# A change to a kernel

A Trainium2 kernel in Tile for eight cores. Each change is traced through the code before it is run; then its result is given, and at the end why.

## The reference

~~~python
import numpy as np
import jax
import jax.numpy as jnp
def _softmax(x, axis=-1):
    return jax.nn.softmax(x, axis=axis)
def _gelu(x):
    return jax.nn.gelu(x, approximate=True)
def _silu(x):
    return jax.nn.silu(x)
def _sigmoid(x):
    return jax.nn.sigmoid(x)
def _layernorm(x, axis=-1, eps=1e-5):
    m = jnp.mean(x, axis=axis, keepdims=True)
    v = jnp.var(x, axis=axis, keepdims=True)
    return (x - m) / jnp.sqrt(v + eps)
def _scatter_add(tgt, idx, src, axis=0):
    return tgt.at[idx].add(src)
def _segment_sum(src, seg, n):
    return jax.ops.segment_sum(src, seg, n)
kernel_name = 'mk_conv_seq_d1_conv_nchw512_a78a9c'
def setup_float32(seed: int = 0):
    np.random.seed(seed)
    _w = jnp.asarray
    def _rec_inputs():
        import jax
        import jax.numpy as jnp
        _gk = jax.random.key(0)
        x = -0.000125 + 0.9999 * jax.random.normal(jax.random.fold_in(_gk, 1), (4, 512, 128, 128), jnp.float32)
        return x
    x = _rec_inputs()
    def _L0_conv_setup():
        import jax, jax.numpy as jnp
        import numpy as np
        B, C, H, W = (4, 512, 128, 128)
        CQ = C // 8
        key = jax.random.key(0)
        ks = jax.random.split(key, 8)
        s = 0.05
        return {'x': jax.random.normal(ks[0], (B, C, H, W), jnp.float32), 'Wq': jax.random.normal(ks[1], (CQ, C), jnp.float32) * s, 'bq': jax.random.normal(ks[2], (CQ,), jnp.float32) * s, 'Wk': jax.random.normal(ks[3], (CQ, C), jnp.float32) * s, 'bk': jax.random.normal(ks[4], (CQ,), jnp.float32) * s, 'Wv': jax.random.normal(ks[5], (C, C), jnp.float32) * s, 'bv': jax.random.normal(ks[6], (C,), jnp.float32) * s, 'gamma': jax.random.uniform(ks[7], (1,), jnp.float32)}
    _L0_conv_all = _L0_conv_setup()
    _L0_conv_in = {k: v for k, v in _L0_conv_all.items() if k in ('Wq', 'bq', 'Wk', 'bk', 'Wv', 'bv', 'gamma', )}
    del _L0_conv_all
    return {
        "x": x,
        "L0_conv_Wq": _L0_conv_in["Wq"],
        "L0_conv_bq": _L0_conv_in["bq"],
        "L0_conv_Wk": _L0_conv_in["Wk"],
        "L0_conv_bk": _L0_conv_in["bk"],
        "L0_conv_Wv": _L0_conv_in["Wv"],
        "L0_conv_bv": _L0_conv_in["bv"],
        "L0_conv_gamma": _L0_conv_in["gamma"],
    }
def reference_float32(x, L0_conv_Wq, L0_conv_bq, L0_conv_Wk, L0_conv_bk, L0_conv_Wv, L0_conv_bv, L0_conv_gamma):
    import jax
    import jax.numpy as jnp
    def _L0_conv_ref(x, Wq, bq, Wk, bk, Wv, bv, gamma):
        import jax, jax.numpy as jnp
        import numpy as np
        B, C, H, W = (4, 512, 128, 128)
        CQ = C // 8
        q = jnp.einsum('oc,bchw->bohw', Wq, x) + bq[None, :, None, None]
        k = jnp.einsum('oc,bchw->bohw', Wk, x) + bk[None, :, None, None]
        v = jnp.einsum('oc,bchw->bohw', Wv, x) + bv[None, :, None, None]
        h = x.shape[2]
        energy_H = jnp.einsum('bchw,bciw->bhwi', q, k)
        diag = jnp.eye(h, dtype=bool)[:, None, :]
        energy_H = jnp.where(diag, -jnp.inf, energy_H)
        energy_W = jnp.einsum('bchw,bchj->bhwj', q, k)
        attn = jax.nn.softmax(jnp.concatenate([energy_H, energy_W], axis=-1), axis=-1)
        attn_H, attn_W = (attn[..., :h], attn[..., h:])
        out = jnp.einsum('bciw,bhwi->bchw', v, attn_H)
        out = out + jnp.einsum('bchj,bhwj->bchw', v, attn_W)
        return gamma[0] * out + x
    def _gn(v, G=32, eps=1e-5):
        B_, C_, H_, W_ = v.shape
        g = v.reshape(B_, G, C_ // G, H_, W_)
        m = jnp.mean(g, axis=(2, 3, 4), keepdims=True)
        s = jnp.var(g, axis=(2, 3, 4), keepdims=True)
        return ((g - m) / jnp.sqrt(s + eps)).reshape(v.shape)
    def _ln_c(v, eps=1e-6):
        m = jnp.mean(v, axis=1, keepdims=True)
        s = jnp.var(v, axis=1, keepdims=True)
        return (v - m) / jnp.sqrt(s + eps)
    def _ln_t(v, eps=1e-5):
        m = jnp.mean(v, axis=-1, keepdims=True)
        s = jnp.var(v, axis=-1, keepdims=True)
        return (v - m) / jnp.sqrt(s + eps)
    def _to_tokens(v):
        B_, C_, H_, W_ = v.shape
        return v.reshape(B_, C_, H_ * W_).transpose(0, 2, 1)
    def _from_tokens(t, like):
        B_, C_, H_, W_ = like.shape
        return t.transpose(0, 2, 1).reshape(B_, C_, H_, W_)
    x = _L0_conv_ref(x, L0_conv_Wq, L0_conv_bq, L0_conv_Wk, L0_conv_bk, L0_conv_Wv, L0_conv_bv, L0_conv_gamma)
    return x
_drawn_inputs = setup_float32
def setup_float32(seed=0):
    import zlib
    import numpy as np
    out = dict(_drawn_inputs(seed))
    spreads = {}
    factors = {}
    for name, (base, spread) in spreads.items():
        noise = np.random.default_rng([zlib.crc32(name.encode()), seed]).standard_normal(out[name].shape)
        drawn = base * np.exp(spread * noise) if base else spread * noise
        out[name] = jnp.asarray(drawn.astype(out[name].dtype))
    for name, factor in factors.items():
        out[name] = (out[name] * factor).astype(out[name].dtype)
    return out
def setup_inputs():
    return {k: jnp.asarray(v).astype(jnp.bfloat16) for k, v in setup_float32(0).items()}
def reference(**inputs):
    out = reference_float32(**{k: v.astype(jnp.float32) for k, v in inputs.items()})
    return jax.tree.map(lambda v: v.astype(jnp.bfloat16), out)
~~~

## The kernel

This version passes the check below.

~~~python
import concourse.bass as bass
from concourse import mybir
from concourse.libnrt import logical_to_physical_core_id, get_dma_mask_from_physical, PhysicalAddress
from concourse.masks import make_identity
BF = mybir.dt.bfloat16
F32 = mybir.dt.float32
ACTF = mybir.ActivationFunctionType
ALU = mybir.AluOpType
AX = mybir.AxisListType
GROUPS = [list(range(8))]
def input_shard_spec():
    return {"x": (None, None, ("core_a", "core_b", "hbm"), None)}
def kernel(tc, ins, outs):
    nc = tc.nc
    x, out = ins["x"], outs[0]
    pid = nc.sync.partition_id()
    P = 128
    def gather(land, z, stream):
        with tc.collective(replica_groups=GROUPS, shared_outs=[land[:]], sems=1,
                           stream=stream, alternate_barrier_sems=True) as cc:
            for arm in tc.SwitchCoreId([mybir.EngineType.Pool], n=256):
                r = arm.logical % 8
                me = arm.pa.phys
                def phys(s):
                    return logical_to_physical_core_id(arm.logical - r + s, arm.node_id_4) % 128
                if r == 0:
                    cc.wait_entry_barrier(synchronizes=[])
                    n = sum(get_dma_mask_from_physical(phys(s), me).bit_count() for s in range(1, 8))
                    cc.wait_inc(cc.sems[0], n, acquire=[land[:]])
                else:
                    pa = PhysicalAddress.from_phys(phys(0))
                    cc.remote_dma(land[:, r - 1], z[:], remote_sem=cc.sems[0], pid=pa.pnc, routing_id=pa.rid,
                                  dma_engine_mask=get_dma_mask_from_physical(me, phys(0)))
    def alltoall(dst, src, pattern, stream="x"):
        with tc.collective(replica_groups=GROUPS, shared_outs=[dst], sems=1, stream=stream) as cc:
            inc = cc.remote_dma_broadcast_einops(dst, src, remote_sem=cc.sems[0], rearrange=pattern)
            cc.wait_inc(cc.sems[0], inc, acquire=[dst])
    with (
        tc.sbuf_pool(name="const", bufs=1) as cp,
        tc.sbuf_pool(name="xp", bufs=2) as xp,
        tc.sbuf_pool(name="vp", bufs=2) as vp,
        tc.sbuf_pool(name="single", bufs=1) as sp,
        tc.sbuf_pool(name="small", bufs=2) as mp,
        tc.sbuf_pool(name="work", bufs=2) as wp,
        tc.sbuf_pool(name="land", bufs=2) as lp,
        tc.psum_pool(name="big", bufs=4) as pb,
        tc.psum_pool(name="pe", bufs=2) as pe,
        tc.psum_pool(name="pt", bufs=2) as pt,
    ):
        xt = {}
        def load_x(b):
            t = xp.tile([P, 4, 2048], BF, name="xs")
            for k in range(4):
                nc.sync.dma_start(out=t[:, k], in_=x[b, k * P:(k + 1) * P].rearrange("p h w -> p (h w)"))
            xt[b] = t
        ident = cp.tile([P, P], BF, name="ident")
        make_identity(nc, ident[:])
        negid = cp.tile([P, P], BF, name="negid")
        nc.vector.tensor_scalar_mul(negid[:], ident[:], -1e30)
        wqkT = cp.tile([P, 4, P], BF, name="wqkT")
        wvT = cp.tile([P, 4, 512], BF, name="wvT")
        bqk = cp.tile([P, 1], F32, name="bqk")
        gam = cp.tile([P, 1], F32, name="gam")
        gbv = cp.tile([P, 4], F32, name="gbv")
        with tc.sbuf_pool(name="wl", bufs=1) as wl:
            wqk = wl.tile([P, 512], BF, name="wqk")
            wv = wl.tile([P, 4, 512], BF, name="wv")
            bqkb = wl.tile([P, 1], BF, name="bqkb")
            gamb = wl.tile([P, 1], BF, name="gamb")
            bvb = wl.tile([P, 4], BF, name="bvb")
            nc.scalar.dma_start(out=wqk[0:64], in_=ins["L0_conv_Wq"][:, :])
            nc.scalar.dma_start(out=wqk[64:128], in_=ins["L0_conv_Wk"][:, :])
            load_x(0)
            nc.scalar.dma_start(out=wv[:], in_=ins["L0_conv_Wv"].rearrange("(m p) c -> p m c", p=P))
            with nc.allow_non_contiguous_dma(reason="small"):
                nc.scalar.dma_start(out=bqkb[0:64], in_=ins["L0_conv_bq"].rearrange("(p o) -> p o", o=1))
                nc.scalar.dma_start(out=bqkb[64:128], in_=ins["L0_conv_bk"].rearrange("(p o) -> p o", o=1))
                nc.scalar.dma_start(out=bvb[:], in_=ins["L0_conv_bv"].rearrange("(m p) -> p m", p=P))
                nc.scalar.dma_start(out=gamb[:], in_=ins["L0_conv_gamma"].rearrange("(p o) -> p o", o=1).broadcast_to([P, 1]))
            nc.vector.tensor_copy(bqk[:], bqkb[:])
            nc.vector.tensor_copy(gam[:], gamb[:])
            nc.vector.tensor_scalar(gbv[:], bvb[:], gam[:], None, op0=ALU.mult)
            tq = pt.tile([P, 4, P], BF, name="tps")
            for k in range(4):
                nc.tensor.transpose(tq[:, k], wqk[:, k * P:(k + 1) * P], ident[:])
            nc.vector.tensor_copy(wqkT[:], tq[:])
            for k in range(4):
                tv = pt.tile([P, 4, P], BF, name="tps")
                for m in range(4):
                    nc.tensor.transpose(tv[:, m], wv[:, m, k * P:(k + 1) * P], ident[:])
                nc.vector.tensor_copy(wvT[:, k].rearrange("p (m c) -> p m c", m=4), tv[:])
        for b in range(4):
            xs = xt[b]
            if b + 1 < 4:
                load_x(b + 1)
            qrow = sp.tile([64, 2048], BF, name="qrow")
            qks = sp.tile([64, 2, 8, 16, 16], BF, name="qks")
            qkc = sp.tile([64, 2, 8, 16, 16], BF, name="qkc")
            for g in range(4):
                ps = pb.tile([P, 512], F32, name="big")
                for k in range(4):
                    nc.tensor.matmul(ps[:], wqkT[:, k], xs[:, k, g * 512:(g + 1) * 512], start=(k == 0), stop=(k == 3))
                nc.vector.tensor_scalar(qrow[:, g * 512:(g + 1) * 512], ps[0:64], bqk[0:64], None, op0=ALU.add)
                for t in range(2):
                    nc.vector.tensor_scalar(
                        qks[:, t, :, :, g * 4:(g + 1) * 4].rearrange("p s w h -> p h s w"),
                        ps[64 * t:64 * t + 64].rearrange("p (h s w) -> p h s w", h=4, s=8),
                        bqk[64 * t:64 * t + 64], None, op0=ALU.add)
            alltoall(qkc[:].rearrange("p t r w h -> p t (r w h)"), qks[:].rearrange("p t r w h -> p t (r w h)"),
                     "R p t (S e) -> S p t (R e)")
            vrow = vp.tile([P, 16, 512], BF, name="vrow")
            for h in range(16):
                ps = pb.tile([P, 512], F32, name="big")
                for k in range(4):
                    nc.tensor.matmul(ps[:], xs[:, k, h * P:(h + 1) * P], wvT[:, k], start=(k == 0), stop=(k == 3))
                nc.scalar.activation(vrow[:, h], ps[:], ACTF.Copy, scale=gam[:])
            vo = sp.tile([P, 16, 516], BF, name="vo")
            alltoall(vo[:, :, 0:512], vrow[:], "R (S w) h c -> S (R h) w c")
            prow = sp.tile([P, 16, P], BF, name="prow")
            nmw = mp.tile([P, 16], F32, name="nmw")
            lw = mp.tile([P, 16], F32, name="lw")
            for g in range(4):
                e = pe.tile([P, 4, P], F32, name="e")
                for i in range(4):
                    h = 4 * g + i
                    kr = qks[:, 1, :, :, h].rearrange("p s w -> p (s w)")
                    nc.tensor.matmul(e[:, i], qrow[:, h * P:(h + 1) * P], kr, start=True, stop=True)
                nc.vector.tensor_reduce(nmw[:, 4 * g:4 * g + 4], e[:], axis=AX.X, op=ALU.max, negate=True)
                for i in range(4):
                    h = 4 * g + i
                    nc.scalar.activation(prow[:, h], e[:, i], ACTF.Exp, bias=nmw[:, h:h + 1], accum_out=lw[:, h:h + 1])
            nc.vector.memset(vo[:, :, 515:516], 0.0)
            lh = mp.tile([P, 16], F32, name="lh")
            for g in range(4):
                qcg = wp.tile([64, 4, 8, 16], BF, name="qcg")
                nc.vector.tensor_copy(qcg[:], qkc[:, 0, :, 4 * g:4 * g + 4, :].rearrange("p r w h -> p w r h"))
                e = pe.tile([P, 4, P], F32, name="e")
                nc.tensor.matmul(e[:], negid[:], ident[:].unsqueeze(1).broadcast_to([P, 4, P]), start=True, stop=False)
                for i in range(4):
                    w = 4 * g + i
                    nc.tensor.matmul(e[:, i], qcg[:, i].rearrange("p r h -> p (r h)"), qkc[:, 1, :, w, :], start=False, stop=(i == 3))
                nc.vector.tensor_reduce(vo[:, 4 * g:4 * g + 4, 512], e[:], axis=AX.X, op=ALU.max, negate=True)
                pc = wp.tile([P, 4, P], BF, name="pc")
                for i in range(4):
                    w = 4 * g + i
                    nc.scalar.activation(pc[:, i], e[:, i], ACTF.Exp, bias=vo[:, w, 512:513], accum_out=lh[:, w:w + 1])
                tp = pt.tile([P, 4, P], BF, name="tps")
                for i in range(4):
                    nc.tensor.transpose(tp[:, i], pc[:, i], ident[:])
                pct = wp.tile([P, 4, P], BF, name="pct")
                nc.vector.tensor_copy(pct[:], tp[:])
                for i in range(4):
                    w = 4 * g + i
                    ps = pb.tile([P, 512], F32, name="big")
                    nc.tensor.matmul(ps[:], pct[:, i], vo[:, w, 0:512], start=True, stop=True)
                    if i % 2:
                        nc.scalar.copy(vo[:, w, 0:512], ps[:])
                    else:
                        nc.vector.tensor_copy(vo[:, w, 0:512], ps[:])
            nc.vector.tensor_copy(vo[:, :, 513], lh[:])
            nc.vector.tensor_tensor(vo[:, :, 514], lh[:], vo[:, :, 513], op=ALU.subtract)
            ohr = sp.tile([P, 16, 516], BF, name="ohr")
            alltoall(ohr[:], vo[:], "R (S h) w c -> S (R w) h c")
            nmr = ohr[:, :, 512]
            lhr = mp.tile([P, 16], F32, name="lhr")
            nc.vector.tensor_tensor(lhr[:], ohr[:, :, 513], ohr[:, :, 514], op=ALU.add)
            nm = mp.tile([P, 16], F32, name="nm")
            ab = mp.tile([P, 2, 16], F32, name="ab")
            den = mp.tile([P, 2, 16], F32, name="den")
            rl = mp.tile([P, 16], F32, name="rl")
            nc.vector.tensor_tensor(nm[:], nmr, nmw[:], op=ALU.min)
            nc.vector.tensor_tensor(ab[:, 0], nm[:], nmr, op=ALU.subtract)
            nc.vector.tensor_tensor(ab[:, 1], nm[:], nmw[:], op=ALU.subtract)
            nc.scalar.activation(ab[:], ab[:], ACTF.Exp)
            nc.vector.tensor_tensor(den[:, 0], ab[:, 0], lhr[:], op=ALU.mult)
            nc.vector.tensor_tensor(den[:, 1], ab[:, 1], lw[:], op=ALU.mult)
            nc.vector.tensor_tensor(rl[:], den[:, 0], den[:, 1], op=ALU.add)
            nc.vector.reciprocal(rl[:], rl[:])
            nc.vector.tensor_tensor(ab[:], ab[:], rl[:].unsqueeze(1).broadcast_to([P, 2, 16]), op=ALU.mult)
            for g in range(4):
                dg = wp.tile([P, 4, P], BF, name="dg")
                tp = pt.tile([P, 4, P], BF, name="tps")
                for i in range(4):
                    h = 4 * g + i
                    nc.vector.tensor_scalar(dg[:, i], ident[:], ab[:, 0, h:h + 1], None, op0=ALU.mult)
                    nc.vector.tensor_scalar(prow[:, h], prow[:, h], ab[:, 1, h:h + 1], None, op0=ALU.mult)
                    nc.tensor.transpose(tp[:, i], prow[:, h], ident[:])
                pwt = wp.tile([P, 4, P], BF, name="pwt")
                nc.scalar.copy(pwt[:], tp[:])
                z = wp.tile([P, 4, 512], BF, name="z")
                for m in range(4):
                    ps = pb.tile([P, 512], F32, name="big")
                    for i in range(4):
                        h = 4 * g + i
                        nc.tensor.matmul(ps[:, i * P:(i + 1) * P], vrow[:, h, m * P:(m + 1) * P], pwt[:, i], start=True, stop=False)
                        nc.tensor.matmul(ps[:, i * P:(i + 1) * P], ohr[:, h, m * P:(m + 1) * P], dg[:, i], start=False, stop=True)
                    nc.vector.scalar_tensor_tensor(z[:, m], ps[:], gbv[:, m:m + 1], xs[:, m, g * 512:(g + 1) * 512], op0=ALU.add, op1=ALU.add)
                land = lp.tile([P, 7, 4, 512], BF, name="land")
                gather(land, z, f"z{g % 2}")
                for r in range(8):
                    ov = out[b].rearrange("(k p) h w -> p k (h w)", p=P)
                    src = z[:] if r == 0 else land[:, r - 1]
                    nc.sync.dma_start(out=ov[:, :, r * 2048 + g * 512:r * 2048 + (g + 1) * 512], in_=src,
                                      cond=(pid == 0), cond_hint=True)
~~~

## The check

Each version is built for the chip and then run in the instruction-level simulator with its race detector on. The run must end, and the outputs must be finite and agree with the reference within bounds. A version can fail by a data race, a semaphore race, a deadlock, NaN or inf, wrong values, a read of memory that it has not written, or a refusal by the build. The simulator fills memory that was never written with NaN and refuses most reads of bytes that still belong to an earlier tile. Tile gives a tile its slot at its first write; tiles of one tag take their slots in the order in which the code first writes them, while other ready work may be reordered; a deadlock over slots is found when the kernel is built.

## Change 1, to the kernel above

~~~diff
--- before.py
+++ after.py
@@ -1,4 +1,3 @@
-import concourse.bass as bass
 from concourse import mybir
 from concourse.libnrt import logical_to_physical_core_id, get_dma_mask_from_physical, PhysicalAddress
 from concourse.masks import make_identity
@@ -8,15 +7,15 @@
 ALU = mybir.AluOpType
 AX = mybir.AxisListType
 GROUPS = [list(range(8))]
+P = 128
 def input_shard_spec():
     return {"x": (None, None, ("core_a", "core_b", "hbm"), None)}
 def kernel(tc, ins, outs):
     nc = tc.nc
     x, out = ins["x"], outs[0]
     pid = nc.sync.partition_id()
-    P = 128
     def gather(land, z, stream):
-        with tc.collective(replica_groups=GROUPS, shared_outs=[land[:]], sems=1,
+        with tc.collective(replica_groups=GROUPS, shared_outs=[land], sems=1,
                            stream=stream, alternate_barrier_sems=True) as cc:
             for arm in tc.SwitchCoreId([mybir.EngineType.Pool], n=256):
                 r = arm.logical % 8
@@ -26,19 +25,22 @@
                 if r == 0:
                     cc.wait_entry_barrier(synchronizes=[])
                     n = sum(get_dma_mask_from_physical(phys(s), me).bit_count() for s in range(1, 8))
-                    cc.wait_inc(cc.sems[0], n, acquire=[land[:]])
+                    cc.wait_inc(cc.sems[0], n, acquire=[land])
                 else:
                     pa = PhysicalAddress.from_phys(phys(0))
-                    cc.remote_dma(land[:, r - 1], z[:], remote_sem=cc.sems[0], pid=pa.pnc, routing_id=pa.rid,
+                    cc.remote_dma(land[:, r - 1], z, remote_sem=cc.sems[0], pid=pa.pnc, routing_id=pa.rid,
                                   dma_engine_mask=get_dma_mask_from_physical(me, phys(0)))
-    def alltoall(dst, src, pattern, stream="x"):
-        with tc.collective(replica_groups=GROUPS, shared_outs=[dst], sems=1, stream=stream) as cc:
-            inc = cc.remote_dma_broadcast_einops(dst, src, remote_sem=cc.sems[0], rearrange=pattern)
-            cc.wait_inc(cc.sems[0], inc, acquire=[dst])
+    def alltoall(*moves):
+        with tc.collective(replica_groups=GROUPS, shared_outs=[m[0] for m in moves], sems=len(moves), stream="x") as cc:
+            incs = [cc.remote_dma_broadcast_einops(d, s, remote_sem=cc.sems[i], rearrange=pat)
+                    for i, (d, s, pat) in enumerate(moves)]
+            for i, (d, s, pat) in enumerate(moves):
+                cc.wait_inc(cc.sems[i], incs[i], acquire=[d])
     with (
         tc.sbuf_pool(name="const", bufs=1) as cp,
-        tc.sbuf_pool(name="xp", bufs=2) as xp,
-        tc.sbuf_pool(name="vp", bufs=2) as vp,
+        tc.sbuf_pool(name="xp", bufs=3) as xp,
+        tc.sbuf_pool(name="vp", bufs=3) as vp,
+        tc.sbuf_pool(name="dbl", bufs=2) as dp,
         tc.sbuf_pool(name="single", bufs=1) as sp,
         tc.sbuf_pool(name="small", bufs=2) as mp,
         tc.sbuf_pool(name="work", bufs=2) as wp,
@@ -47,75 +49,118 @@
         tc.psum_pool(name="pe", bufs=2) as pe,
         tc.psum_pool(name="pt", bufs=2) as pt,
     ):
-        xt = {}
-        def load_x(b):
-            t = xp.tile([P, 4, 2048], BF, name="xs")
-            for k in range(4):
-                nc.sync.dma_start(out=t[:, k], in_=x[b, k * P:(k + 1) * P].rearrange("p h w -> p (h w)"))
-            xt[b] = t
+        xt, vt, vot, oht, pr = {}, {}, {}, {}, {}
+        qkt = sp.tile([P, 2, 8, 16, 16], BF, name="qkt")
+        qks, qkc = qkt[0:64], qkt[64:128]
         ident = cp.tile([P, P], BF, name="ident")
-        make_identity(nc, ident[:])
         negid = cp.tile([P, P], BF, name="negid")
-        nc.vector.tensor_scalar_mul(negid[:], ident[:], -1e30)
         wqkT = cp.tile([P, 4, P], BF, name="wqkT")
         wvT = cp.tile([P, 4, 512], BF, name="wvT")
         bqk = cp.tile([P, 1], F32, name="bqk")
         gam = cp.tile([P, 1], F32, name="gam")
         gbv = cp.tile([P, 4], F32, name="gbv")
-        with tc.sbuf_pool(name="wl", bufs=1) as wl:
-            wqk = wl.tile([P, 512], BF, name="wqk")
-            wv = wl.tile([P, 4, 512], BF, name="wv")
-            bqkb = wl.tile([P, 1], BF, name="bqkb")
-            gamb = wl.tile([P, 1], BF, name="gamb")
-            bvb = wl.tile([P, 4], BF, name="bvb")
-            nc.scalar.dma_start(out=wqk[0:64], in_=ins["L0_conv_Wq"][:, :])
-            nc.scalar.dma_start(out=wqk[64:128], in_=ins["L0_conv_Wk"][:, :])
-            load_x(0)
-            nc.scalar.dma_start(out=wv[:], in_=ins["L0_conv_Wv"].rearrange("(m p) c -> p m c", p=P))
-            with nc.allow_non_contiguous_dma(reason="small"):
-                nc.scalar.dma_start(out=bqkb[0:64], in_=ins["L0_conv_bq"].rearrange("(p o) -> p o", o=1))
-                nc.scalar.dma_start(out=bqkb[64:128], in_=ins["L0_conv_bk"].rearrange("(p o) -> p o", o=1))
-                nc.scalar.dma_start(out=bvb[:], in_=ins["L0_conv_bv"].rearrange("(m p) -> p m", p=P))
-                nc.scalar.dma_start(out=gamb[:], in_=ins["L0_conv_gamma"].rearrange("(p o) -> p o", o=1).broadcast_to([P, 1]))
-            nc.vector.tensor_copy(bqk[:], bqkb[:])
-            nc.vector.tensor_copy(gam[:], gamb[:])
-            nc.vector.tensor_scalar(gbv[:], bvb[:], gam[:], None, op0=ALU.mult)
-            tq = pt.tile([P, 4, P], BF, name="tps")
-            for k in range(4):
-                nc.tensor.transpose(tq[:, k], wqk[:, k * P:(k + 1) * P], ident[:])
-            nc.vector.tensor_copy(wqkT[:], tq[:])
-            for k in range(4):
-                tv = pt.tile([P, 4, P], BF, name="tps")
-                for m in range(4):
-                    nc.tensor.transpose(tv[:, m], wv[:, m, k * P:(k + 1) * P], ident[:])
-                nc.vector.tensor_copy(wvT[:, k].rearrange("p (m c) -> p m c", m=4), tv[:])
-        for b in range(4):
+        bqkb = cp.tile([P, 1], BF, name="bqkb")
+        gamb = cp.tile([P, 1], BF, name="gamb")
+        bvb = cp.tile([P, 4], BF, name="bvb")
+        def load_x(b):
+            t = xp.tile([P, 2, 4, 1024], BF, name="xs")
+            for G in range(2):
+                for k in range(0, 4, 2):
+                    nc.sync.dma_start(out=t[:, G, k:k + 2], in_=x[b, k * P:(k + 2) * P, 8 * G:8 * G + 8].rearrange("(k p) h w -> p k (h w)", p=P))
+            xt[b] = t
+        sa = vp.tile([P, 16, 256], BF, name="vrow")
+        sb = vp.tile([P, 16, 256], BF, name="vrow")
+        wqk = sb[:, 0:2].rearrange("p a c -> p (a c)")
+        wv = sa[:].rearrange("p (m a) c -> p m (a c)", m=4)[:, :, 0:512]
+        nc.scalar.dma_start(out=wqk[0:64], in_=ins["L0_conv_Wq"][:, :])
+        nc.scalar.dma_start(out=wqk[64:128], in_=ins["L0_conv_Wk"][:, :])
+        load_x(0)
+        nc.scalar.dma_start(out=wv, in_=ins["L0_conv_Wv"].rearrange("(m p) c -> p m c", p=P))
+        with nc.allow_non_contiguous_dma(reason="small"):
+            nc.scalar.dma_start(out=bqkb[0:64], in_=ins["L0_conv_bq"].rearrange("(p o) -> p o", o=1))
+            nc.scalar.dma_start(out=bqkb[64:128], in_=ins["L0_conv_bk"].rearrange("(p o) -> p o", o=1))
+            nc.scalar.dma_start(out=bvb[:], in_=ins["L0_conv_bv"].rearrange("(m p) -> p m", p=P))
+            nc.scalar.dma_start(out=gamb[:], in_=ins["L0_conv_gamma"].rearrange("(p o) -> p o", o=1).broadcast_to([P, 1]))
+        make_identity(nc, ident[:])
+        nc.vector.tensor_scalar_mul(negid[:], ident[:], -1e30)
+        nc.vector.tensor_copy(bqk[:], bqkb[:])
+        nc.vector.tensor_copy(gam[:], gamb[:])
+        nc.vector.tensor_scalar(gbv[:], bvb[:], gam[:], None, op0=ALU.mult)
+        tq = pt.tile([P, 4, P], BF, name="tps")
+        for k in range(4):
+            nc.tensor.transpose(tq[:, k], wqk[:, k * P:(k + 1) * P], ident[:])
+        nc.vector.tensor_copy(wqkT[:], tq[:])
+        for k in range(4):
+            tv = pt.tile([P, 4, P], BF, name="tps")
+            for m in range(4):
+                nc.tensor.transpose(tv[:, m], wv[:, m, k * P:(k + 1) * P], ident[:])
+            nc.vector.tensor_copy(wvT[:, k].rearrange("p (m c) -> p m c", m=4), tv[:])
+        def qk_proj(b):
             xs = xt[b]
-            if b + 1 < 4:
-                load_x(b + 1)
             qrow = sp.tile([64, 2048], BF, name="qrow")
-            qks = sp.tile([64, 2, 8, 16, 16], BF, name="qks")
-            qkc = sp.tile([64, 2, 8, 16, 16], BF, name="qkc")
             for g in range(4):
                 ps = pb.tile([P, 512], F32, name="big")
                 for k in range(4):
-                    nc.tensor.matmul(ps[:], wqkT[:, k], xs[:, k, g * 512:(g + 1) * 512], start=(k == 0), stop=(k == 3))
-                nc.vector.tensor_scalar(qrow[:, g * 512:(g + 1) * 512], ps[0:64], bqk[0:64], None, op0=ALU.add)
+                    nc.tensor.matmul(ps[:], wqkT[:, k], xs[:, g // 2, k, (g % 2) * 512:(g % 2) * 512 + 512], start=(k == 0), stop=(k == 3))
+                nc.scalar.activation(qrow[:, g * 512:(g + 1) * 512], ps[0:64], ACTF.Identity, bias=bqk[0:64])
                 for t in range(2):
                     nc.vector.tensor_scalar(
                         qks[:, t, :, :, g * 4:(g + 1) * 4].rearrange("p s w h -> p h s w"),
                         ps[64 * t:64 * t + 64].rearrange("p (h s w) -> p h s w", h=4, s=8),
                         bqk[64 * t:64 * t + 64], None, op0=ALU.add)
-            alltoall(qkc[:].rearrange("p t r w h -> p t (r w h)"), qks[:].rearrange("p t r w h -> p t (r w h)"),
-                     "R p t (S e) -> S p t (R e)")
-            vrow = vp.tile([P, 16, 512], BF, name="vrow")
-            for h in range(16):
-                ps = pb.tile([P, 512], F32, name="big")
-                for k in range(4):
-                    nc.tensor.matmul(ps[:], xs[:, k, h * P:(h + 1) * P], wvT[:, k], start=(k == 0), stop=(k == 3))
-                nc.scalar.activation(vrow[:, h], ps[:], ACTF.Copy, scale=gam[:])
-            vo = sp.tile([P, 16, 516], BF, name="vo")
-            alltoall(vo[:, :, 0:512], vrow[:], "R (S w) h c -> S (R h) w c")
+            pr[b] = [qrow]
+        def v_proj(u):
+            b, f = u // 2, u % 2
+            xs = xt[b]
+            vt[u] = vp.tile([P, 16, 256], BF, name="vrow")
+            for h2 in range(8):
+                ps = pb.tile([P, 2, 256], F32, name="big")
+                for i in range(2):
+                    h = 2 * h2 + i
+                    for k in range(4):
+                        nc.tensor.matmul(ps[:, i], xs[:, h // 8, k, (h % 8) * P:(h % 8 + 1) * P], wvT[:, k, 256 * f:256 * f + 256],
+                                         start=(k == 0), stop=(k == 3))
+                nc.scalar.activation(vt[u][:, 2 * h2:2 * h2 + 2], ps[:], ACTF.Copy, scale=gam[:])
+        def mv_qk():
+            return (qkc.rearrange("p t r w h -> p t (r w h)"), qks.rearrange("p t r w h -> p t (r w h)"),
+                    "R p t (S e) -> S p t (R e)")
+        def mv_v(u):
+            vot[u] = dp.tile([P, 16, 256], BF, name="vo")
+            return (vot[u][:], vt[u][:], "R (S w) h c -> S (R h) w c")
+        def mv_o(u):
+            oht[u] = dp.tile([P, 16, 256], BF, name="ohr")
+            return (oht[u][:], vot[u][:], "R (S h) w c -> S (R w) h c")
+        def mv_st(b):
+            sr = mp.tile([P, 16, 4], BF, name="sr")
+            pr[b].append(sr)
+            return (sr[:], pr[b][2][:], "R (S h) w c -> S (R w) h c")
+        def col_weights(b):
+            pct = sp.tile([P, 16, P], BF, name="pct")
+            sc = mp.tile([P, 16, 4], BF, name="sc")
+            lh = mp.tile([P, 16], F32, name="lh")
+            nc.vector.memset(sc[:, :, 3:4], 0.0)
+            for g in range(4):
+                qcg = wp.tile([P, 4, 8, 16], BF, name="qcg")[64:128]
+                nc.vector.tensor_copy(qcg, qkc[:, 0, :, 4 * g:4 * g + 4, :].rearrange("p r w h -> p w r h"))
+                e = pe.tile([P, 4, P], F32, name="e")
+                nc.tensor.matmul(e[:], negid[:], ident[:].unsqueeze(1).broadcast_to([P, 4, P]), start=True, stop=False)
+                for i in range(4):
+                    w = 4 * g + i
+                    nc.tensor.matmul(e[:, i], qcg[:, i].rearrange("p r h -> p (r h)"), qkc[:, 1, :, w, :], start=False, stop=(i == 3))
+                nc.vector.tensor_reduce(sc[:, 4 * g:4 * g + 4, 0], e[:], axis=AX.X, op=ALU.max, negate=True)
+                pc = wp.tile([P, 4, P], BF, name="pc")
+                for i in range(4):
+                    w = 4 * g + i
+                    nc.scalar.activation(pc[:, i], e[:, i], ACTF.Exp, bias=sc[:, w, 0:1], accum_out=lh[:, w:w + 1])
+                tp = pt.tile([P, 4, P], BF, name="tps")
+                for i in range(4):
+                    nc.tensor.transpose(tp[:, i], pc[:, i], ident[:])
+                nc.scalar.copy(pct[:, 4 * g:4 * g + 4], tp[:])
+            nc.vector.tensor_copy(sc[:, :, 1], lh[:])
+            nc.vector.tensor_tensor(sc[:, :, 2], lh[:], sc[:, :, 1], op=ALU.subtract)
+            pr[b] += [pct, sc]
+        def row_weights(b):
+            qrow = pr[b][0]
             prow = sp.tile([P, 16, P], BF, name="prow")
             nmw = mp.tile([P, 16], F32, name="nmw")
             lw = mp.tile([P, 16], F32, name="lw")
@@ -129,45 +174,27 @@
                 for i in range(4):
                     h = 4 * g + i
                     nc.scalar.activation(prow[:, h], e[:, i], ACTF.Exp, bias=nmw[:, h:h + 1], accum_out=lw[:, h:h + 1])
-            nc.vector.memset(vo[:, :, 515:516], 0.0)
-            lh = mp.tile([P, 16], F32, name="lh")
-            for g in range(4):
-                qcg = wp.tile([64, 4, 8, 16], BF, name="qcg")
-                nc.vector.tensor_copy(qcg[:], qkc[:, 0, :, 4 * g:4 * g + 4, :].rearrange("p r w h -> p w r h"))
-                e = pe.tile([P, 4, P], F32, name="e")
-                nc.tensor.matmul(e[:], negid[:], ident[:].unsqueeze(1).broadcast_to([P, 4, P]), start=True, stop=False)
-                for i in range(4):
-                    w = 4 * g + i
-                    nc.tensor.matmul(e[:, i], qcg[:, i].rearrange("p r h -> p (r h)"), qkc[:, 1, :, w, :], start=False, stop=(i == 3))
-                nc.vector.tensor_reduce(vo[:, 4 * g:4 * g + 4, 512], e[:], axis=AX.X, op=ALU.max, negate=True)
-                pc = wp.tile([P, 4, P], BF, name="pc")
-                for i in range(4):
-                    w = 4 * g + i
-                    nc.scalar.activation(pc[:, i], e[:, i], ACTF.Exp, bias=vo[:, w, 512:513], accum_out=lh[:, w:w + 1])
-                tp = pt.tile([P, 4, P], BF, name="tps")
-                for i in range(4):
-                    nc.tensor.transpose(tp[:, i], pc[:, i], ident[:])
-                pct = wp.tile([P, 4, P], BF, name="pct")
-                nc.vector.tensor_copy(pct[:], tp[:])
-                for i in range(4):
-                    w = 4 * g + i
-                    ps = pb.tile([P, 512], F32, name="big")
-                    nc.tensor.matmul(ps[:], pct[:, i], vo[:, w, 0:512], start=True, stop=True)
-                    if i % 2:
-                        nc.scalar.copy(vo[:, w, 0:512], ps[:])
-                    else:
-                        nc.vector.tensor_copy(vo[:, w, 0:512], ps[:])
-            nc.vector.tensor_copy(vo[:, :, 513], lh[:])
-            nc.vector.tensor_tensor(vo[:, :, 514], lh[:], vo[:, :, 513], op=ALU.subtract)
-            ohr = sp.tile([P, 16, 516], BF, name="ohr")
-            alltoall(ohr[:], vo[:], "R (S h) w c -> S (R w) h c")
-            nmr = ohr[:, :, 512]
+            pr[b] += [prow, nmw, lw]
+        def column(u):
+            pct, vo = pr[u // 2][1], vot[u]
+            for w2 in range(8):
+                ps = pb.tile([P, 2, 256], F32, name="big")
+                for i in range(2):
+                    w = 2 * w2 + i
+                    nc.tensor.matmul(ps[:, i], pct[:, w], vo[:, w], start=True, stop=True)
+                if w2 % 4 != 3:
+                    nc.scalar.copy(vo[:, 2 * w2:2 * w2 + 2], ps[:])
+                else:
+                    nc.vector.tensor_copy(vo[:, 2 * w2:2 * w2 + 2], ps[:])
+        def combine(b):
+            _, _, _, sr, prow, nmw, lw = pr[b]
             lhr = mp.tile([P, 16], F32, name="lhr")
-            nc.vector.tensor_tensor(lhr[:], ohr[:, :, 513], ohr[:, :, 514], op=ALU.add)
             nm = mp.tile([P, 16], F32, name="nm")
             ab = mp.tile([P, 2, 16], F32, name="ab")
             den = mp.tile([P, 2, 16], F32, name="den")
             rl = mp.tile([P, 16], F32, name="rl")
+            nmr = sr[:, :, 0]
+            nc.vector.tensor_tensor(lhr[:], sr[:, :, 1], sr[:, :, 2], op=ALU.add)
             nc.vector.tensor_tensor(nm[:], nmr, nmw[:], op=ALU.min)
             nc.vector.tensor_tensor(ab[:, 0], nm[:], nmr, op=ALU.subtract)
             nc.vector.tensor_tensor(ab[:, 1], nm[:], nmw[:], op=ALU.subtract)
@@ -177,28 +204,72 @@
             nc.vector.tensor_tensor(rl[:], den[:, 0], den[:, 1], op=ALU.add)
             nc.vector.reciprocal(rl[:], rl[:])
             nc.vector.tensor_tensor(ab[:], ab[:], rl[:].unsqueeze(1).broadcast_to([P, 2, 16]), op=ALU.mult)
-            for g in range(4):
-                dg = wp.tile([P, 4, P], BF, name="dg")
+            dg = sp.tile([P, 16, P], BF, name="dg")
+            pwt = sp.tile([P, 16, P], BF, name="pwt")
+            for g in range(4):
                 tp = pt.tile([P, 4, P], BF, name="tps")
                 for i in range(4):
                     h = 4 * g + i
-                    nc.vector.tensor_scalar(dg[:, i], ident[:], ab[:, 0, h:h + 1], None, op0=ALU.mult)
                     nc.vector.tensor_scalar(prow[:, h], prow[:, h], ab[:, 1, h:h + 1], None, op0=ALU.mult)
+                    nc.vector.tensor_scalar(dg[:, h], ident[:], ab[:, 0, h:h + 1], None, op0=ALU.mult)
                     nc.tensor.transpose(tp[:, i], prow[:, h], ident[:])
-                pwt = wp.tile([P, 4, P], BF, name="pwt")
-                nc.scalar.copy(pwt[:], tp[:])
-                z = wp.tile([P, 4, 512], BF, name="z")
-                for m in range(4):
+                nc.scalar.copy(pwt[:, 4 * g:4 * g + 4], tp[:])
+            pr[b] = (dg, pwt)
+        def final(u, G):
+            b, f = u // 2, u % 2
+            ohr, xs, vrow = oht[u], xt[b], vt[u]
+            dg, pwt = pr[b]
+            for g in (2 * G, 2 * G + 1):
+                for m in range(2):
                     ps = pb.tile([P, 512], F32, name="big")
                     for i in range(4):
                         h = 4 * g + i
-                        nc.tensor.matmul(ps[:, i * P:(i + 1) * P], vrow[:, h, m * P:(m + 1) * P], pwt[:, i], start=True, stop=False)
-                        nc.tensor.matmul(ps[:, i * P:(i + 1) * P], ohr[:, h, m * P:(m + 1) * P], dg[:, i], start=False, stop=True)
-                    nc.vector.scalar_tensor_tensor(z[:, m], ps[:], gbv[:, m:m + 1], xs[:, m, g * 512:(g + 1) * 512], op0=ALU.add, op1=ALU.add)
-                land = lp.tile([P, 7, 4, 512], BF, name="land")
-                gather(land, z, f"z{g % 2}")
-                for r in range(8):
-                    ov = out[b].rearrange("(k p) h w -> p k (h w)", p=P)
-                    src = z[:] if r == 0 else land[:, r - 1]
-                    nc.sync.dma_start(out=ov[:, :, r * 2048 + g * 512:r * 2048 + (g + 1) * 512], in_=src,
-                                      cond=(pid == 0), cond_hint=True)
+                        nc.tensor.matmul(ps[:, i * P:(i + 1) * P], vrow[:, h, m * P:(m + 1) * P], pwt[:, h], start=True, stop=False)
+                        nc.tensor.matmul(ps[:, i * P:(i + 1) * P], ohr[:, h, m * P:(m + 1) * P], dg[:, h], start=False, stop=True)
+                    k = 2 * f + m
+                    xv = xs[:, G, k, (g % 2) * 512:(g % 2) * 512 + 512]
+                    nc.vector.scalar_tensor_tensor(xv, ps[:], gbv[:, k:k + 1], xv, op0=ALU.add, op1=ALU.add)
+        def emit(u, G):
+            b, f = u // 2, u % 2
+            zs = xt[b][:, G, 2 * f:2 * f + 2]
+            land = lp.tile([P, 7, 2, 1024], BF, name="land")
+            gather(land[:], zs, f"z{G}")
+            ov = out[b, 256 * f:256 * f + 256].rearrange("(k p) h w -> p k (h w)", p=P)
+            for r in range(8):
+                o = r * 2048 + G * 1024
+                nc.sync.dma_start(out=ov[:, :, o:o + 1024], in_=zs if r == 0 else land[:, r - 1], cond=(pid == 0), cond_hint=True)
+        qk_proj(0)
+        alltoall(mv_qk())
+        load_x(1)
+        v_proj(0)
+        alltoall(mv_v(0))
+        load_x(2)
+        v_proj(1)
+        col_weights(0)
+        alltoall(mv_v(1), mv_st(0))
+        row_weights(0)
+        column(0)
+        alltoall(mv_o(0))
+        for u in range(8):
+            b, f = u // 2, u % 2
+            if u + 2 < 8:
+                if f == 0:
+                    qk_proj(b + 1)
+                    v_proj(u + 2)
+                    alltoall(mv_qk(), mv_v(u + 2))
+                else:
+                    v_proj(u + 2)
+                    col_weights(b + 1)
+                    alltoall(mv_v(u + 2), mv_st(b + 1))
+                    row_weights(b + 1)
+            if f == 0:
+                combine(b)
+            final(u, 0)
+            emit(u, 0)
+            final(u, 1)
+            if u + 1 < 8:
+                column(u + 1)
+                alltoall(mv_o(u + 1))
+            emit(u, 1)
+            if u == 1:
+                load_x(3)
~~~

### Trace

1. The diff, in order.
 - `gather` takes access patterns instead of tiles. `P` moves to module level and an import goes.
 - `alltoall(*moves)` runs several moves in one collective, one semaphore each.
 - Pools: xs and vrow get 3 slots, and a new "dbl" pool holds vo and ohr with 2 each.
 - `qkt` is one [128,2,8,16,16] tile. `qks` is partitions 0-63 and `qkc` is 64-127.
 - The weight staging pool goes; `sa` and `sb` (tag vrow) stage the weights.
 - xs becomes [P, 2, 4, 1024], with each x load covering two k blocks.
 - The loop body splits into functions over `u = 2b + f`, f being the channel half. Statistics move to `sc`/`sr`.
 - The sum with x is made in place in xs, and `land` becomes [P,7,2,1024].
 - The state `pr[b]` is a list that several functions extend, and `combine` replaces it.

2. Space, in bytes per partition.
 - const about 5824; xs 3 x 16384 = 49152; vrow 3 x 8192 = 24576; vo and ohr 4 x 8192 = 32768.
 - single: qkt 8192 and five tags of 4096 (qrow, pct, prow, dg, pwt) = 28672.
 - work 2 x (1024 + 1024) = 4096; land 2 x 28672 = 57344; small about 1792.
 - The sum is about 204224. The Trainium skill's SBUF page gives about 208 KiB usable, 212992. It fits by about 8.5 KiB.

3. Staging. `wqk = sb[:, 0:2]` flattened is [P,512]. `wv` views `sa` as four rows of 1024 and takes 512 of each, so it covers m = 0..3. Every byte the transposes read is loaded first. vrow slots: sa 0, sb 1, v0 2. v1 then waits for the `wv` transposes and v2 for the `wqk` ones, both earlier in the code and independent of v1 and v2. v3, at u=1, takes v0's slot after `final(0, 1)`. No cycle there.

4. xs slots. x0, x1 and x2 fill three, and `load_x(3)` comes after `emit(1, 1)`, the last reader of x0. First use of x3 is `qk_proj(3)` at u=4. Does `xv` overwrite x too early? `v_proj(1)` runs before the loop and `final(0, 0)` inside it; for b=1, `v_proj(3)` is at u=1 and `final(2, 0)` at u=2. Every projection of a batch precedes its first overwrite, and each half f touches only its own k = 2f, 2f+1.

5. Partition halves of `qkt`. Row energies use `qrow` and `qks`, both from partition 0; column energies use `qcg` sliced `[64:128]` and `qkc`, both from 64, so contraction rows match. In `col_weights` the K=64 matmuls all start at row 64. Within one `e` tile they share a bank only with the earlier full-height `negid` matmul, so two differing half-height row tiles do not write one bank there. Row energies use another `e` tile. Overwrite order: `row_weights(0)` reads `qks` before `qk_proj(1)` at u=0, and `col_weights(0)` reads `qkc` before `mv_qk` at u=0. Batch 1's readers are at u=1, before u=2 rewrites them.

6. vo and ohr, two slots each. vot[0] is last read by `mv_o(0)` before the loop, so vot[2] at u=0 has a slot. vot[1] ends with `mv_o(1)` at u=0, and vot[3] starts at u=1. oht[2] arrives at the end of u=1, and oht[0] was last read in `final(0, 1)` at u=0. Both rotate in code order.

7. Operands and PSUM. `v_proj` places two groups of 256 fp32 columns in one 2 KiB bank. The second `start` clears the bits, not the data (the skill's PSUM page), and group i=0 has already had all four k matmuls in program order, so its sums stand. Identity with a [64,1] bias reads 64 partitions from 0. `scalar_tensor_tensor` has one PSUM input and one SBUF tensor. `sc` gets columns 0, 1, 2 and the memset column 3 before `mv_st` sends it, so nothing unwritten travels.

8. The list `pr[b]`, for b=0. `qk_proj`: `[qrow]`. `col_weights`: `[qrow, pct, sc]`. `mv_st` appends `sr` at index 3 and sends index 2, `sc`. `row_weights` adds prow, nmw, lw, seven entries, matching the unpacking in `combine`. `column(0)`, before the loop, takes `pr[0][1]` = pct. All as intended so far.

9. Does index 1 still mean pct at the next `column`? Trip u=0: f is 0, so `combine(b)` runs and ends with `pr[b] = (dg, pwt)`. Then `final(0, 0)`, `emit(0, 0)`, `final(0, 1)`, then `column(u + 1)` = `column(1)`. There `pct, vo = pr[u // 2][1], vot[u]` reads `pr[0][1]`, which is now `pwt`. Its shape is [P,16,P], the same as pct's, so `pct[:, w]` is legal and written, and nothing refuses it.

10. The effect. `pwt[:, h]` holds transposed, normalised row weights of this core's rows; `column(1)` applies them as column weights of column w. Channels 256 to 511 of batch 0 get a mixture with the wrong weights. `mv_o(1)` carries it into oht[1], and `final(1, G)` multiplies it by `dg`.
 - u=1: `column(2)` uses `pr[1][1]`. `combine(1)` has not run, so that is the true pct.
 - u=2: `combine(1)` runs, then `column(3)` takes pwt.
 - u=6: `column(7)` does the same.

 So the upper half of the channels is wrong in all four batches. Values are finite, since pwt holds softmax weights. The column term is about as large as the attention output itself, far beyond rounding.

11. Can another fault come earlier? pwt is an ordinary live tile, so its reads are ordered by the tile history, and `combine(1)` at u=2 rewrites its slot after `column(1)`. pct's slot, rewritten by `col_weights(1)` at u=1, has its last true reader in `column(0)`. Gathers alternate streams z0 and z1 with two `land` slots. Each paired move waits on its own semaphore by its own count. The internals of the collective calls are not printed, so no fault is drawn from them.

12. Weighing. Slots, space, operands and order close. The rebinding in `combine` before `column(2b + 1)` is certain on every schedule and in every batch. The forecast is a run that ends with finite outputs which disagree with the reference in channels 256-511.

Verdict before the run: it gives wrong values (chance of passing: 3 in 100).

### Result

The version gave wrong values.

~~~text
AssertionError: relative error 2.405962e-01 > 2e-2
assert 0.24059617525751395 < 0.02
~~~

## Trying a fix

Step 9 found it: the relative error 2.405962e-01 against 2e-2 comes from `column(2b + 1)` taking `pwt` at index 1 after `combine(b)` rebinds `pr[b]`. The repair keeps `pct` at index 1 beyond `combine` and gives `final` its `pwt` from index 2.

~~~diff
--- before.py
+++ after.py
@@ -215,9 +215,9 @@
                     nc.tensor.transpose(tp[:, i], prow[:, h], ident[:])
                 nc.scalar.copy(pwt[:, 4 * g:4 * g + 4], tp[:])
-            pr[b] = (dg, pwt)
+            pr[b] = (dg, pr[b][1], pwt)
         def final(u, G):
             b, f = u // 2, u % 2
             ohr, xs, vrow = oht[u], xt[b], vt[u]
-            dg, pwt = pr[b]
+            dg, _, pwt = pr[b]
             for g in (2 * G, 2 * G + 1):
                 for m in range(2):
~~~

`column(2b + 1)` then reads the true column weights, and `final` still gets `dg` and `pwt`. The one `pct` slot must now live through `column(2b + 1)` at u = 2b; `col_weights(b + 1)` rewrites it only at u = 2b + 1, so no cycle arises. No tile or byte is added. The failing run already got as far as the comparison, so only a smaller value error hidden below this one remains a risk. Chance of passing: 93 in 100.

The patched version passed the check.

The run confirms the repair within the simulator's bounds; the patched version was not run on a chip. It cures the fault: `column` now reads the same tile before and after `combine`. It gives up no part of the change and adds no tile. Each `pct` stays live until `column(2b + 1)`, as the split needs, and `final` is the other reader of the rebound entry, mended with it.

## Why change 1 failed

The rule is plain Python, taken from the code: a name or list entry looked up late gives whatever object stands there then. Before the change, `pct` was a local name used in the same pass of the loop that wrote it, so nothing could rebind it. A chip would compute the same wrong channels, since the wrong tile is fixed when the program is built (chip run: not run).

The trace in hindsight. Steps 8 to 10 decided it: the list was followed up to `combine`, then read again at `column(1)`. Step 3 has the vrow slots in the wrong order: the code writes `sb` (through `wqk`) before `sa` (through `wv`), so `sb` gets its slot first, and v1 follows the `wqk` transposes and v2 the `wv` ones; there is no cycle that way either.

Step 11 is false where it says "Each paired move waits on its own semaphore by its own count": `cc.wait_inc` executes nothing by default, and later uses of the buffer in `acquire=` wait for the count. In the patched version the last reader of `pct` is `column(2b + 1)`, no longer the `column(0)` that step 11 names for batch 0.

The patched version keeps the same pools, slots and collectives, so the doubts about space, slot rotation and the exchanges are settled for the build and the simulator.

To carry over. When functions share state through a name or a container entry, and one of them rebinds it, follow every later lookup in the order in which the calls are made, above all where the tile found there has the same shape and dtype as the one meant.
